# A change to a kernel

A Trainium2 kernel in Tile for eight cores. Each change is traced through the code before it is run; then its result is given, and at the end why.

## The inputs

From the reference program:

~~~python
kernel_name = 'mk_adj_resnorm_d2_adj_r2_a623fd'
_drawn_inputs = setup_float32
def setup_float32(seed: int=0):
    np.random.seed(seed)
    _w = jnp.asarray
    def _rec_inputs():
        import jax
        import jax.numpy as jnp
        _gk = jax.random.key(0)
        x = -0.000929 + 1 * jax.random.normal(jax.random.fold_in(_gk, 1), (8192, 64), jnp.float32)
        _a = jax.random.bernoulli(jax.random.fold_in(_gk, 2), 0.000488281, (8192, 8192))
        _a = jnp.logical_or(_a, jnp.swapaxes(_a, -1, -2))
        _a = jnp.logical_or(_a, jnp.eye(8192, dtype=bool))
        _af = _a.astype(jnp.float32)
        adj = _af
        return (x, adj)
    x, adj = _rec_inputs()
    def _L0_gnn_setup():
        import jax, jax.numpy as jnp
        import numpy as np
        N, D_IN, D_OUT = (8192, 64, 64)
        AVG_DEG = 32.0
        L2_EPS = 1e-12
        key = jax.random.key(0)
        kx, ka, kw, kb = jax.random.split(key, 4)
        X = jax.random.normal(kx, (N, D_IN), dtype=jnp.float32)
        adj = (jax.random.uniform(ka, (N, N)) < AVG_DEG / N).astype(jnp.float32)
        bound = 1.0 / np.sqrt(2 * D_IN)
        W = jax.random.uniform(kw, (2 * D_IN, D_OUT), dtype=jnp.float32, minval=-bound, maxval=bound)
        b = jax.random.uniform(kb, (D_OUT,), dtype=jnp.float32, minval=-bound, maxval=bound)
        return {'X': X, 'adj': adj, 'W': W, 'b': b}
    _L0_gnn_all = _L0_gnn_setup()
    _L0_gnn_in = {k: v for k, v in _L0_gnn_all.items() if k in ('W', 'b')}
    del _L0_gnn_all
    def _L1_gnn_setup():
        import jax, jax.numpy as jnp
        import numpy as np
        N = 8192
        F = 64
        O = 64
        key = jax.random.key(0)
        k1, k2, k3 = jax.random.split(key, 3)
        features = jax.random.normal(k1, (N, F), dtype=jnp.float32)
        adj = jax.random.uniform(k2, (N, N), dtype=jnp.float32)
        W = jax.random.normal(k3, (O, 2 * F), dtype=jnp.float32)
        return {'features': features, 'adj': adj, 'W': W}
    _L1_gnn_all = _L1_gnn_setup()
    _L1_gnn_in = {k: v for k, v in _L1_gnn_all.items() if k in ('W',)}
    del _L1_gnn_all
    return {'x': x, 'adj': adj, 'L0_gnn_W': _L0_gnn_in['W'], 'L0_gnn_b': _L0_gnn_in['b'], 'L1_gnn_W': _L1_gnn_in['W']}
def setup_float32(seed=0):
    import zlib
    import numpy as np
    out = dict(_drawn_inputs(seed))
    spreads = {}
    factors = {'L0_gnn_b': 2.874}
    for name, (base, spread) in spreads.items():
        noise = np.random.default_rng([zlib.crc32(name.encode()), seed]).standard_normal(out[name].shape)
        drawn = base * np.exp(spread * noise) if base else spread * noise
        out[name] = jnp.asarray(drawn.astype(out[name].dtype))
    for name, factor in factors.items():
        out[name] = (out[name] * factor).astype(out[name].dtype)
    return out
def setup_inputs():
    return {k: jnp.asarray(v).astype(jnp.bfloat16) for k, v in setup_float32(0).items()}
~~~

## The kernel

This version passes the check below.

~~~python
from concourse import mybir, masks
import concourse.bass as bass
def input_shard_spec():
    return {"adj": (("core_a", "core_b", "hbm"), None), "x": (("core_a", "core_b", "hbm"), None)}
def kernel(tc, ins, outs):
    nc = tc.nc
    bf, f32 = mybir.dt.bfloat16, mybir.dt.float32
    OP = mybir.AluOpType
    AF = mybir.ActivationFunctionType
    x, adj, W0, b0, W1 = (ins[k] for k in ("x", "adj", "L0_gnn_W", "L0_gnn_b", "L1_gnn_W"))
    out = outs[0]
    GROUPS = [list(range(8))]
    NB = 32
    adj_v = adj[:, :].rearrange("(g i rb) (a c) -> rb g a i c", g=4, i=32, rb=8, a=4)
    x_v = x[:, :].rearrange("(p r) f -> p (r f)", p=128)
    out_v = out[:, :].rearrange("(c p r) f -> p c (r f)", c=8, p=128)
    ENG = {mybir.EngineType.DVE, mybir.EngineType.PE, mybir.EngineType.Activation, mybir.EngineType.Pool}
    with (
        tc.tile_pool(name="const", bufs=1) as cp,
        tc.tile_pool(name="ld", bufs=4) as lp,
        tc.tile_pool(name="adjT", bufs=1) as ap_,
        tc.tile_pool(name="work", bufs=3) as wp,
        tc.tile_pool(name="pset", bufs=1, space=bass.MemoryType.PSUM) as pset,
        tc.tile_pool(name="pacc", bufs=2, space=bass.MemoryType.PSUM) as pacc,
        tc.tile_pool(name="pm", bufs=2, space=bass.MemoryType.PSUM) as pm,
    ):
        xo = cp.tile([128, 8, 64], bf, name="xo")
        w0s = cp.tile([64, 2, 64], bf, name="w0s")
        w1r = cp.tile([64, 128], bf, name="w1r")
        bias = cp.tile([128, 64], bf, name="bias")
        nc.sync.dma_start(out=xo[:].rearrange("p t f -> p (t f)"), in_=x_v)
        nc.scalar.dma_start(out=w0s[:], in_=W0[:, :].rearrange("(t k) n -> k t n", t=2))
        eps = cp.tile([128, 1], f32, name="eps")
        warm = cp.tile([128, 1], f32, name="warm")
        nc.vector.memset(eps[:], 1e-5)
        nc.scalar.activation(out=warm[:], in_=eps[:], func=AF.Sqrt)
        yall = [cp.tile([128, 8, 64], bf, name=f"ya{k}") for k in range(8)]
        xw = cp.tile([128, 8, 8, 65], bf, name="xw")
        og = [cp.tile([128, 8, 256], bf, name=f"og{h}") for h in range(2)]
        xwo = cp.tile([128, 8, 65], bf, name="xwo")
        z0 = cp.tile([128, 8, 64], f32, name="z0")
        d2 = cp.tile([128, 8], f32, name="d2")
        e2 = cp.tile([128, 8], f32, name="e2")
        identb = cp.tile([128, 128], bf, name="identb")
        identf = cp.tile([128, 128], f32, name="identf")
        zero = cp.tile([128, 128], bf, name="zero")
        wcen = cp.tile([64, 64], f32, name="wcen")
        w1t = cp.tile([64, 64], bf, name="w1t")
        w1c = cp.tile([64, 64], f32, name="w1c")
        ob = [cp.tile([128, 4, 64], bf, name=f"ob{h}") for h in range(2)]
        cc_cm = tc.collective(replica_groups=GROUPS, shared_outs=[y[:] for y in yall] + [xw[:], og[0][:], og[1][:]], sems=11)
        ms_cm = tc.manual_schedule(engines=ENG)
        cc = cc_cm.__enter__()
        ms_cm.__enter__()
        masks.make_identity(nc, identb[:])
        masks.make_identity(nc, identf[:])
        nc.gpsimd.memset(xwo[:, :, 64:65], 1.0)
        nc.vector.memset(zero[:], 0.0)
        xto_p = pset.tile([64, 8, 128], bf, name="xto_p", tag="s0")
        xto = cp.tile([64, 8, 128], bf, name="xto")
        for k in range(8):
            nc.tensor.transpose(out=xto_p[:, k, :], in_=xo[:, k, :], identity=identb[:])
        nc.scalar.copy(out=xto[:, 0:4, :], in_=xto_p[:, 0:4, :])
        nc.vector.tensor_copy(out=xto[:, 4:8, :], in_=xto_p[:, 4:8, :])
        zo_p = [pset.tile([128, 8, 64], f32, name=f"zo_p{t}", tag=f"s{1 + t}") for t in range(2)]
        for t in range(2):
            for k in range(8):
                nc.tensor.matmul(out=zo_p[t][:, k, :], lhsT=xto[:, k, :], rhs=w0s[:, 1 - t, :], start=True, stop=True)
        nc.scalar.copy(out=xwo[:, 0:4, 0:64], in_=zo_p[0][:, 0:4, :])
        nc.vector.tensor_copy(out=xwo[:, 4:8, 0:64], in_=zo_p[0][:, 4:8, :])
        inc = cc.remote_dma_broadcast_einops(
            xw[:].rearrange("p e k f -> p (e k f)"), xwo[:].rearrange("p k f -> p (k f)"), remote_sem=cc.sems[8],
            repeat="R (m e) f -> S (R m) (e f)", sizes={"e": 8},
        )
        cc.wait_inc(cc.sems[8], inc, acquire=[xw[:]])
        nc.scalar.dma_start(out=bias[:], in_=b0[None, :].to_broadcast([128, 64]))
        nc.scalar.dma_start(out=w1r[:], in_=W1[:, :])
        def setup2():
            nc.vector.tensor_tensor(
                out=z0[:], in0=zo_p[1][:], in1=bias[:].unsqueeze(1).to_broadcast([128, 8, 64]), op=OP.add
            )
            st, mv = cp.tile([64, 6], f32, name="wst"), cp.tile([64, 2], f32, name="wmv")
            nc.vector.bn_stats(out=st[:], in_=w1r[:, 64:128])
            nc.vector.bn_aggr(out=mv[:], in_=st[:])
            nc.vector.tensor_scalar(out=wcen[:], in0=w1r[:, 64:128], scalar1=mv[:, 0:1], scalar2=None, op0=OP.subtract)
            w1p = pm.tile([64, 64], bf, name="w1p", tag="m")
            nc.tensor.transpose(out=w1p[:], in_=w1r[:, 0:64], identity=identb[0:64, 0:64])
            w1q = pm.tile([64, 64], f32, name="w1q", tag="m")
            nc.tensor.transpose(out=w1q[:], in_=wcen[:], identity=identf[0:64, 0:64])
            nc.scalar.copy(out=w1t[:], in_=w1p[:])
            nc.scalar.copy(out=w1c[:], in_=w1q[:])
            for j in range(4):
                acc2.append(pset.tile([128, 512], f32, name=f"acc2{j}", tag=f"s{j}"))
                nc.tensor.matmul(out=acc2[j][:, 0:128], lhsT=zero[:], rhs=zero[:], start=True, stop=False, skip_group_check=True)
        acc2 = []
        def a2(rb):
            return acc2[rb // 2][:, 64 * (rb % 2):64 * (rb % 2) + 64]
        adjT = [ap_.tile([128, NB, 128], f32, name=f"aT{k}") for k in range(8)]
        aTb = [
            t[:].rearrange("p t i -> p (t i)").bitcast(bf).rearrange("p (t i two) -> p t i two", t=NB, two=2) for t in adjT
        ]
        st8 = [dict() for _ in range(8)]
        def wt(rb, name, shape, dt=f32):
            st8[rb][name] = wp.tile(shape, dt, name=name)
            return st8[rb][name]
        def load_t(rb, g):
            A = lp.tile([128, 1024], f32, name="A")
            nc.sync.dma_start(out=A[:].bitcast(bf), in_=adj_v[rb, g])
            st8[rb][g] = A
        def tr(rb, g, lo=0, hi=NB):
            nc.vector.transpose(
                out=adjT[rb][:, lo:hi, 32 * g:32 * g + 32],
                in_=st8[rb][g][:].rearrange("p (q b) -> p b q", b=NB)[:, lo:hi, :],
            )
        def l1(rb, lo=0, hi=64):
            if lo == 0:
                st8[rb]["acc"] = pacc.tile([128, 65], f32, name="acc")
                nc.tensor.matmul(out=st8[rb]["acc"][:], lhsT=identb[:], rhs=xwo[:, rb, :], start=True, stop=False)
            acc = st8[rb]["acc"]
            for r in range(lo, hi):
                nc.tensor.matmul(
                    out=acc[:], lhsT=aTb[rb][:, r // 2, :, r % 2], rhs=xw[:, r // 8, r % 8, :], start=False, stop=(r == 63)
                )
        def ln_a(rb, fast):
            acc = st8[rb]["acc"]
            d1, z, zr = wt(rb, "d1", [128, 1]), wt(rb, "z", [128, 64]), wt(rb, "zr", [128, 64])
            sq, ss, rn = wt(rb, "sq", [128, 64]), wt(rb, "ss", [128, 1]), wt(rb, "rn", [128, 1])
            nc.vector.tensor_scalar(out=d1[:], in0=acc[:, 64:65], scalar1=1.0, scalar2=None, op0=OP.max)
            nc.vector.scalar_tensor_tensor(out=z[:], in0=z0[:, rb, :], scalar=d1[:], in1=acc[:, 0:64], op0=OP.mult, op1=OP.add)
            nc.scalar.activation(out=zr[:], in_=z[:], func=AF.Relu)
            if fast:
                nc.vector.scalar_tensor_tensor(out=sq[:], in0=z[:], scalar=0.0, in1=z[:], op0=OP.max, op1=OP.mult, accum_out=ss[:])
            else:
                nc.scalar.activation(out=sq[:], in_=zr[:], func=AF.Square, accum_out=ss[:])
            nc.scalar.activation(out=rn[:], in_=ss[:], func=AF.Sqrt)
            nc.scalar.copy(out=d2[:, rb:rb + 1], in_=acc[:, 64:65])
            nc.gpsimd.tensor_scalar(out=e2[:, rb:rb + 1], in0=d2[:, rb:rb + 1], scalar1=d2[:, rb:rb + 1], scalar2=1e-5, op0=OP.mult, op1=OP.mult)
        def ln_b(rb):
            u, n, e1 = wt(rb, "u", [128, 64]), wt(rb, "n", [128, 1]), wt(rb, "e1", [128, 1])
            s = st8[rb]
            nc.vector.scalar_tensor_tensor(out=n[:], in0=s["d1"][:], scalar=1e-12, in1=s["rn"][:], op0=OP.mult, op1=OP.max)
            nc.vector.tensor_scalar(out=e1[:], in0=n[:], scalar1=n[:], scalar2=1e-5, op0=OP.mult, op1=OP.mult)
            nc.vector.scalar_tensor_tensor(out=u[:], in0=xo[:, rb, :], scalar=n[:], in1=s["zr"][:], op0=OP.mult, op1=OP.add)
        def ln_c(rb):
            s = st8[rb]
            st, rs = wt(rb, "st", [128, 6]), wt(rb, "rs", [128, 1])
            nc.vector.bn_stats(out=st[:], in_=s["u"][:].unsqueeze(2).to_broadcast([128, 64, 2]))
            nc.scalar.activation(out=rs[:], in_=st[:, 2:3], func=AF.Sqrt, scale=1.0 / 64, bias=s["e1"][:])
        def ln_d(rb):
            nc.vector.reciprocal(out=st8[rb]["rs"][:], in_=st8[rb]["rs"][:])
        def pe_t(rb):
            ut_p = pm.tile([64, 128], f32, name="ut_p", tag="m")
            nc.tensor.transpose(out=ut_p[:], in_=st8[rb]["u"][:], identity=identf[:])
            ut = wt(rb, "ut", [64, 128])
            nc.scalar.copy(out=ut[:], in_=ut_p[:])
        def pe_y(rb):
            y_p = pm.tile([128, 64], f32, name="y_p", tag="m")
            nc.tensor.matmul(out=y_p[:], lhsT=st8[rb]["ut"][:], rhs=w1c[:], start=True, stop=True)
            ymine = wt(rb, "ymine", [128, 64], bf)
            nc.scalar.activation(out=ymine[:], in_=y_p[:], func=AF.Copy, scale=st8[rb]["rs"][:])
            ya = yall[rb]
            inc = cc.remote_dma_broadcast_einops(
                ya[:].rearrange("p e f -> p (e f)"), ymine[:], remote_sem=cc.sems[rb],
                repeat="R (m e) f -> S (R m) (e f)", sizes={"e": 8},
            )
            cc.wait_inc(cc.sems[rb], inc, acquire=[ya[:]])
        def pe_s0(rb):
            s = st8[rb]
            rd, x1s = wt(rb, "rd", [128, 1]), wt(rb, "x1s", [128, 64], bf)
            nc.gpsimd.tensor_scalar(out=rd[:], in0=s["rs"][:], scalar1=d2[:, rb:rb + 1], scalar2=None, op0=OP.mult)
            nc.gpsimd.tensor_scalar(
                out=x1s[:], in0=s["u"][:], scalar1=s["st"][:, 1:2], scalar2=rd[:], op0=OP.subtract, op1=OP.mult
            )
        def pe_s1(rb):
            xst_p = pm.tile([64, 128], bf, name="xst_p", tag="m")
            nc.tensor.transpose(out=xst_p[:], in_=st8[rb]["x1s"][:], identity=identb[:])
            xst = wt(rb, "xst", [64, 128], bf)
            nc.scalar.copy(out=xst[:], in_=xst_p[:])
        def pe_s2(rb):
            xst = st8[rb]["xst"]
            nc.tensor.matmul(out=a2(rb), lhsT=xst[:], rhs=w1t[:], start=False, stop=False, skip_group_check=True)
            nc.tensor.matmul(out=a2(rb), lhsT=xst[:], rhs=identb[0:64, 0:64], start=False, stop=False, skip_group_check=True)
        def l2(k, rb):
            for e in range(8):
                r = 8 * e + k
                nc.tensor.matmul(
                    out=a2(rb), lhsT=aTb[rb][:, r // 2, :, r % 2], rhs=yall[k][:, e, :],
                    start=False, stop=(k == 7 and e == 7), skip_group_check=True,
                )
        for rb in range(8):
            for g in range(4):
                load_t(rb, g)
        def run(kq):
            for k, q in kq:
                l2(k, q)
        done = set()
        for t in range(8):
            p, pp = t - 1, t - 2
            early, was_early = p >= 3, pp >= 3
            todo = [(k, q) for k in range(pp + 1 if t >= 4 else pp) for q in range(p + 1) if (k, q) not in done]
            if t == 7:
                todo, rest = todo[:9], todo[9:] + [(k, 7) for k in range(6)]
            done.update(todo)
            if t == 1:
                setup2()
            if was_early:
                ln_d(pp)
            tr(t, 0)
            if was_early:
                pe_t(pp)
            if p >= 0:
                l1(p, 0, 20)
            if pp >= 0:
                if not was_early:
                    pe_t(pp)
                    ln_d(pp)
            if p >= 0 and not was_early:
                l1(p, 20, 40)
            if pp >= 0:
                pe_y(pp)
                pe_s0(pp)
            if p >= 0:
                l1(p, 20 if was_early else 40, 64)
            tr(t, 1)
            if pp >= 0:
                pe_s1(pp)
                run(todo[:2])
                pe_s2(pp)
            run(todo[2:])
            if p >= 0 and early:
                ln_a(p, p == 6)
            tr(t, 2)
            if p >= 0:
                if early:
                    ln_b(p)
                else:
                    ln_a(p, False)
            if t < 7:
                if early:
                    ln_c(p)
                tr(t, 3)
                if p >= 0 and not early:
                    ln_b(p)
                    ln_c(p)
        for c in range(4):
            tr(7, 3, 8 * c, 8 * c + 8)
            if c == 0:
                ln_c(6)
                pe_t(6)
            l1(7, 16 * c, 16 * c + 16)
        ln_d(6)
        pe_y(6)
        ln_a(7, True)
        run(rest[:5])
        ln_b(7)
        pe_s0(6)
        pe_t(7)
        ln_c(7)
        ln_d(7)
        run(rest[5:7])
        pe_y(7)
        pe_s0(7)
        pe_s1(6)
        run(rest[7:8])
        pe_s2(6)
        run(rest[8:])
        run([(6, q) for q in range(5)])
        pe_s1(7)
        run([(6, q) for q in range(5, 7)])
        pe_s2(7)
        run([(6, 7)])
        run([(7, q) for q in range(8)])
        n2 = [dict() for _ in range(4)]
        def stat(j):
            s = n2[j]
            s["st"] = cp.tile([128, 2, 3], f32, name=f"st2{j}")
            s["rs"] = cp.tile([128, 2], f32, name=f"rs2{j}")
            s["nb"] = cp.tile([128, 2], f32, name=f"nb2{j}")
            nc.vector.bn_stats(
                out=s["st"][:].rearrange("p h c -> p (h c)"), in_=acc2[j][:, 0:128].rearrange("p (h f) -> p f h", h=2)
            )
            for h in range(2):
                nc.scalar.activation(
                    out=s["rs"][:, h:h + 1], in_=s["st"][:, h, 2:3], func=AF.Sqrt, scale=1.0 / 64,
                    bias=e2[:, 2 * j + h:2 * j + h + 1],
                )
        def norm(j):
            s = n2[j]
            nc.vector.reciprocal(out=s["rs"][:], in_=s["rs"][:])
            if j < 3:
                nc.vector.scalar_tensor_tensor(
                    out=s["nb"][:], in0=s["st"][:, :, 1], scalar=-1.0, in1=s["rs"][:], op0=OP.mult, op1=OP.mult
                )
            for h in range(2):
                o = ob[j // 2][:, 2 * (j % 2) + h, :]
                if h == 0 or j == 3:
                    nc.vector.tensor_scalar(
                        out=o, in0=a2(2 * j + h), scalar1=s["st"][:, h, 1:2], scalar2=s["rs"][:, h:h + 1],
                        op0=OP.subtract, op1=OP.mult,
                    )
                else:
                    nc.scalar.activation(
                        out=o, in_=a2(2 * j + h), func=AF.Identity, scale=s["rs"][:, h:h + 1], bias=s["nb"][:, h:h + 1]
                    )
        def send(h):
            inc = cc.remote_dma_broadcast_einops(
                og[h][:], ob[h][:].rearrange("p a f -> p (a f)"), remote_sem=cc.sems[9 + h], repeat="R p f -> S p R f"
            )
            cc.wait_inc(cc.sems[9 + h], inc, acquire=[og[h][:]])
            nc.sync.dma_start(out=out_v[:, :, 256 * h:256 * h + 256], in_=og[h][:])
        stat(0)
        stat(1)
        norm(0)
        stat(2)
        norm(1)
        send(0)
        stat(3)
        norm(2)
        norm(3)
        send(1)
        ms_cm.__exit__(None, None, None)
        cc_cm.__exit__(None, None, None)
~~~

## The check

Each version is built for the chip and then run in the instruction-level simulator with its race detector on. The run must end, and the outputs must be finite and agree with the reference within bounds. A version can fail by a data race, a semaphore race, a deadlock, NaN or inf, wrong values, a read of memory that it has not written, or a refusal by the build. The simulator fills memory that was never written with NaN and refuses most reads of bytes that still belong to an earlier tile. Tile gives a tile its slot at its first write; tiles of one tag take their slots in the order in which the code first writes them, while other ready work may be reordered; a deadlock over slots is found when the kernel is built.

## Change 1, to the kernel above

~~~diff
--- before.py
+++ after.py
@@ -1,5 +1,6 @@
 from concourse import mybir, masks
 import concourse.bass as bass
+from concourse.libnrt import PhysicalAddress, get_dma_mask_from_physical, logical_to_physical_core_id
 def input_shard_spec():
     return {"adj": (("core_a", "core_b", "hbm"), None), "x": (("core_a", "core_b", "hbm"), None)}
 def kernel(tc, ins, outs):
@@ -48,12 +49,14 @@
         w1t = cp.tile([64, 64], bf, name="w1t")
         w1c = cp.tile([64, 64], f32, name="w1c")
         ob = [cp.tile([128, 4, 64], bf, name=f"ob{h}") for h in range(2)]
-        cc_cm = tc.collective(replica_groups=GROUPS, shared_outs=[y[:] for y in yall] + [xw[:], og[0][:], og[1][:]], sems=11)
         ms_cm = tc.manual_schedule(engines=ENG)
-        cc = cc_cm.__enter__()
         ms_cm.__enter__()
         masks.make_identity(nc, identb[:])
         masks.make_identity(nc, identf[:])
+        for h in range(2):
+            nc.vector.memset(og[h][:], 0.0)
+        cc_cm = tc.collective(replica_groups=GROUPS, shared_outs=[y[:] for y in yall] + [xw[:], og[0][:], og[1][:]], sems=11)
+        cc = cc_cm.__enter__()
         nc.gpsimd.memset(xwo[:, :, 64:65], 1.0)
         nc.vector.memset(zero[:], 0.0)
         xto_p = pset.tile([64, 8, 128], bf, name="xto_p", tag="s0")
@@ -303,10 +306,21 @@
                         out=o, in_=a2(2 * j + h), func=AF.Identity, scale=s["rs"][:, h:h + 1], bias=s["nb"][:, h:h + 1]
                     )
         def send(h):
-            inc = cc.remote_dma_broadcast_einops(
-                og[h][:], ob[h][:].rearrange("p a f -> p (a f)"), remote_sem=cc.sems[9 + h], repeat="R p f -> S p R f"
-            )
-            cc.wait_inc(cc.sems[9 + h], inc, acquire=[og[h][:]])
+            for arm in tc.SwitchCoreId([mybir.EngineType.Pool], n=128):
+                rank = arm.logical % 8
+                dst = logical_to_physical_core_id(arm.logical - rank)
+                to = PhysicalAddress.from_phys(dst)
+                mask = get_dma_mask_from_physical(int(arm) % 128, dst)
+                cc.remote_dma(
+                    og[h][:, rank, :], ob[h][:].rearrange("p a f -> p (a f)"), remote_sem=cc.sems[9 + h],
+                    pid=to.pnc, routing_id=to.rid, dma_engine_mask=mask,
+                )
+                if rank == 0:
+                    total = sum(
+                        bin(get_dma_mask_from_physical(logical_to_physical_core_id(arm.logical + r), dst)).count("1")
+                        for r in range(8)
+                    )
+                    cc.wait_inc(cc.sems[9 + h], total, acquire=[og[h][:]])
             nc.sync.dma_start(out=out_v[:, :, 256 * h:256 * h + 256], in_=og[h][:])
         stat(0)
         stat(1)
@@ -318,5 +332,5 @@
         norm(2)
         norm(3)
         send(1)
+        cc_cm.__exit__(None, None, None)
         ms_cm.__exit__(None, None, None)
-        cc_cm.__exit__(None, None, None)
~~~

### Trace

1. The hunks, in order.
 - Import: three names for physical core ids and DMA masks.
 - Entry: `ms_cm` is now entered before `cc_cm`. The identity builds move ahead of the collective, and two DVE memsets zero `og[0]` and `og[1]` ([128, 8, 256] bf16). The `shared_outs` list and `sems=11` are unchanged.
 - `send(h)`: the broadcast into every core's `og[h]` becomes one `remote_dma` per core, inside a Pool `SwitchCoreId`, addressed to the group's first core. Only the arm with `rank == 0` waits on `cc.sems[9 + h]`. The output DMA stays outside the switch.
 - Exit: `cc_cm` now exits before `ms_cm`.

2. Nesting. Before, the order was cc enter, ms enter, ms exit, cc exit. Now it is ms enter, cc enter, cc exit, ms exit. Both are properly nested. `cc.remote_dma_broadcast_einops`, `cc.wait_inc` and `cc.sems[...]` are first used after `cc = cc_cm.__enter__()`. The two `make_identity` calls before it use only `nc` and local tiles.

3. The new memsets. `nc.vector.memset(og[h][:], 0.0)` is a DVE write to SBUF, legal for bf16. Both `og` tiles come from the bufs=1 pool `cp` and are created above the memset under distinct names, so they do not share a slot. Size is unchanged: 8 * 256 * 2 = 4096 bytes per partition each, already present. No space sum is needed.

4. Can a peer's data land in `og` on the first core before its memset, and be zeroed? The memset is traced before `cc_cm.__enter__()`, which names `og[0][:]` and `og[1][:]` in `shared_outs`. The collective's ready signal for these tiles therefore follows their local writes as Tile tracks them. There is also a data chain. A peer's `send(0)` follows its layer-2 work, which needs `xw` and every `yall[k]`, including the first core's contribution. On the first core that contribution is produced by later instructions, among them `nc.vector.tensor_copy` into `xwo`, on the same DVE queue as the memsets. VectorE is strict FIFO. The suspicion closes on the ready signal together with this chain.

5. Source and destination of the new send. `ob[h]` is [128, 4, 64], rearranged to [128, 256]. The destination `og[h][:, rank, :]` is [128, 256]. Shapes and dtype agree. In the former pattern `"R p f -> S p R f"`, sender R filled `og[:, R, :]`; the new index `rank = arm.logical % 8` gives the same place. Rank 0 fills columns 0..255 of the flattened row, rank 3 fills 768..1023, rank 7 fills 1792..2047. The eight writes are disjoint and cover `og[h]` on the destination.

6. Which core is the destination? `dst = logical_to_physical_core_id(arm.logical - rank)`. For logical 0, 3 and 7, `arm.logical - rank` is 0. For logical 11, rank is 3 and the base is 8. Every member of a group of eight selects that group's core 0, so `og[h]` on cores 1 to 7 receives no remote write at all.

7. Semaphore count. Each sender uses `mask = get_dma_mask_from_physical(int(arm) % 128, dst)`. The receiver sums the set bits of the mask for `logical_to_physical_core_id(arm.logical + r)` with r = 0..7. The two agree if `int(arm)` is the physical id, which its use as first argument implies. Each participating engine's last descriptor posts +1, so a count by mask bits is plausible, and waiting for the full sum means every contribution has landed. `cc.sems[9]` and `cc.sems[10]` each carry one `send`, so `send(1)` cannot satisfy the wait of `send(0)`. Whether `remote_dma` adds a remainder up to 16 is not visible in the printed code, so this is not counted as a fault.

8. Local order in `send(h)`. The remote DMA on Pool reads `ob[h]`, written by `norm` on DVE and ACT. Tile tracks these accesses and schedules the arms as a unit. On rank 0, `cc.wait_inc(..., acquire=[og[h][:]])` makes the tile available, and the following `nc.sync.dma_start` reads `og[h]`; the acquire inside the switch is an access that the read depends on. A missing edge would show as a race on rank 0, but the printed code gives no sign of one.

9. Can a core hang? The arms of ranks 1..7 announce no count on `sems[9 + h]`, matching the absence of remote increments there. Rank 0 waits for eight senders, and each sender reaches `send` without depending on rank 0's wait. `send(0)` sits before `stat(3)`; the Pool wait there holds up only Pool, and its earlier `pe_s0` work is done. No cycle.

10. What does the output DMA carry? `nc.sync.dma_start(out=out_v[:, :, 256 * h:256 * h + 256], in_=og[h][:])` is outside the switch, so all eight cores run it. `out_v` is the full 8192 by 64 output: c=8, p=128, 8 rows of 64 elements, of which h=0 covers columns 0..255 and h=1 covers 256..511.
 - Rank 0: all eight slices are real data, so its output is complete.
 - Rank 3: its own 1024 rows went to core 0's `og[h][:, 3, :]`, and nothing was written to its local `og`. The DMA sends 128 * 2048 zeros for h=0 and the same for h=1.
 - Rank 7: the same.
 The bytes are initialised by the memset, so there is no NaN and no unwritten read. They are finite and wrong: every element of `out` on seven cores is 0, its own shard included.

11. Does anything else fill `out` on those cores? `out_v` appears only in this DMA. The kernel declares `input_shard_spec` for `adj` and `x` only, and nothing declares the output sharded or owned by core 0. Before the change each core stored the whole result. Whether the comparison reads only the first core's copy is not settled by the printed code. If it does, the gather suffices; if every core's output is compared, seven copies fail.

12. Weighing. Races, semaphore counts and initialisation close as far as the printed lines reach, with some residual risk in the mask count and in the switch inside a manual schedule. The fact certain on every schedule is that cores 1 to 7 store zeros as the full output. Layer-normalised values have order-one magnitude, so zeros are far outside any bound. The forecast is finite wrong values, with a substantial chance of passing if only the first core's output is compared.

Verdict before the run: it gives wrong values (chance of passing: 45 in 100).

### Result

The version passed the check.

## Why change 1 passed

A near version deadlocked:

~~~text
concourse.bass_interp.DeadlockException: Deadlock detected!
 Core 0 deadlocked waiting for Sem110 (collective_9_88), sem=96 is_ge 128 in instruction I-4862
 Core 0 deadlocked waiting for Sem97 (barrier_Pool_Activation_PE_DVE_SP_release), sem=0 is_ge 1 in instruction I-4015
~~~

From that version to this one:

~~~diff
--- before.py
+++ after.py
@@ -317,5 +317,9 @@
                 )
                 if rank == 0:
-                    cc.wait_inc(cc.sems[9 + h], 8 * bin(mask).count("1"), acquire=[og[h][:]])
+                    total = sum(
+                        bin(get_dma_mask_from_physical(logical_to_physical_core_id(arm.logical + r), dst)).count("1")
+                        for r in range(8)
+                    )
+                    cc.wait_inc(cc.sems[9 + h], total, acquire=[og[h][:]])
             nc.sync.dma_start(out=out_v[:, :, 256 * h:256 * h + 256], in_=og[h][:])
         stat(0)
~~~

The easiest place to break was the announced count on `cc.sems[9 + h]`. `cc.wait_inc`, as called here, executes nothing. It declares a total that this core's later accesses to `og[h]`, and the kernel's end, wait for. The total must equal what the eight senders really add.

The near version announced `8 * bin(mask).count("1")`, with `mask` taken from rank 0's own route to itself. The message shows `sem=96 is_ge 128` on `collective_9_88`, which is likely `cc.sems[9]`, from `send(0)`. 128 is 8 * 16, so that mask has 16 bits, while the senders together added 96. Some masks are therefore narrower; which ones is not printed. The barrier wait at `is_ge 1` likely only follows from this one.

The passing line sums `get_dma_mask_from_physical(logical_to_physical_core_id(arm.logical + r), dst)` over `range(8)`. That is the same mask each sender passes as `dma_engine_mask`.

The other arms announce nothing, and the join pads them, so the output DMA after the switch does not hang there. Cores 1 to 7 store the memset's zeros. The pass implies that these copies do not decide the check. The count rule rests on how `cc.wait_inc` declares a total and on the message; the chip was not run.

The trace in hindsight. Step 12 went wrong. Step 11 had left open whether only the first core's copy is compared, yet step 12 built the forecast on all eight being compared. The printed code pointed the other way: `nc.vector.memset(og[h][:], 0.0)` makes the unfilled copies defined, and `dst` sends every slice to the group's first core. That fits a result read from that core alone. The zeros of step 10 are not contradicted.

Step 7 saw the per-sender sum but only called it plausible. It never asked whether masks differ in width, which is what separates 96 from 128. It also left open whether `remote_dma` pads each sender to 16; eight padded senders would have added 128, so the 96 in the message rules that out.

Step 9 wrote "the Pool wait there holds up only Pool". There is no such wait, since `cc.wait_inc`, as called here, is a declaration. Step 8 rightly named the acquire as what the read depends on, but did not say which count applies: `nc.sync.dma_start` comes after the join, so it waits for the largest count over the arms.

To carry over. When a broadcast becomes per-sender `remote_dma` calls with engine masks, sum the mask bits over every sender's own route to the receiver instead of multiplying one route's count. When results are gathered to one core, settle which core's output is checked before calling the other copies a failure.
